# Start-up order of the attention stage: loads of x, first-batch statistics and normalisation, and the waits around them

A Trainium2 kernel in raw Bass, reviewed for correctness before it was run.

## The reference

~~~python
import numpy as np
import jax
import jax.numpy as jnp
def _softmax(x, axis=-1):
    return jax.nn.softmax(x, axis=axis)
def _gelu(x):
    return jax.nn.gelu(x, approximate=True)
def _silu(x):
    return jax.nn.silu(x)
def _sigmoid(x):
    return jax.nn.sigmoid(x)
def _layernorm(x, axis=-1, eps=1e-05):
    m = jnp.mean(x, axis=axis, keepdims=True)
    v = jnp.var(x, axis=axis, keepdims=True)
    return (x - m) / jnp.sqrt(v + eps)
def _scatter_add(tgt, idx, src, axis=0):
    return tgt.at[idx].add(src)
def _segment_sum(src, seg, n):
    return jax.ops.segment_sum(src, seg, n)
kernel_name = 'mk_xattn_ffn_d2_seqx_r4_18616d'
def setup_inputs(seed: int=0):
    np.random.seed(seed)
    _w = jnp.asarray
    def _rec_inputs():
        import jax
        import jax.numpy as jnp
        _rk = jax.random.key(seed)
        x = 7.22e-05 + 1 * jax.random.normal(jax.random.fold_in(_rk, 1), (32, 100, 256), jnp.float32)
        _lenS = 100 - jax.random.randint(jax.random.fold_in(_rk, 7), (32,), 0, max(1, 100 // 4) + 1, jnp.int32)
        _lenS2 = 361 - jax.random.randint(jax.random.fold_in(_rk, 8), (32,), 0, max(1, 361 // 4) + 1, jnp.int32)
        _ctx_1024P = jax.random.normal(jax.random.fold_in(_rk, 11), (32, 16, 256), jnp.float32)
        _ctx_1024c = jax.random.dirichlet(jax.random.fold_in(_rk, 511), 0.3 * jnp.ones((16,), jnp.float32), (32, 361))
        _ctx_1024t = jnp.einsum('bsk,bkd->bsd', _ctx_1024c, _ctx_1024P)
        _ctx_1024t = _ctx_1024t * jax.lax.rsqrt(jnp.mean(jnp.square(_ctx_1024t)) + 1e-12) * 0.953939
        ctx_1024 = 4.13588e-05 + 0.999923 * (_ctx_1024t + 0.3 * jax.random.normal(jax.random.fold_in(_rk, 611), (32, 361, 256), jnp.float32))
        return (x, ctx_1024)
    x, ctx_1024 = _rec_inputs()
    def _L0_xattn_setup():
        import jax, jax.numpy as jnp
        import numpy as np
        B, LQ, LK, D = (4, 512, 512, 256)
        H = 16
        HD = D // H
        key = jax.random.key(seed)
        ks = jax.random.split(key, 4)
        std = 0.02
        return {'x': jax.random.normal(ks[0], (B, LQ, D), dtype=jnp.float32), 'text_input': jax.random.normal(ks[1], (B, LK, D), dtype=jnp.float32), 'Wq': jax.random.normal(ks[2], (D, D), dtype=jnp.float32) * std, 'bq': jnp.zeros((D,), dtype=jnp.float32), 'Wkv': jax.random.normal(ks[3], (D, 2 * D), dtype=jnp.float32) * std, 'bkv': jnp.zeros((2 * D,), dtype=jnp.float32)}
    _L0_xattn_all = _L0_xattn_setup()
    _L0_xattn_in = {k: v for k, v in _L0_xattn_all.items() if k in ('Wq', 'bq', 'Wkv', 'bkv')}
    del _L0_xattn_all
    def _L0_ffn_setup():
        import jax, jax.numpy as jnp
        import numpy as np
        E, D, F = (8, 256, 1024)
        LN_EPS = 1e-05
        key = jax.random.key(seed)
        k = jax.random.split(key, 8)
        x = jax.random.normal(k[0], (4, 512, D), jnp.float32)
        centroids = jax.random.normal(k[1], (E, D), jnp.float32) * 0.1
        ln_g = jnp.ones((E, D), jnp.float32)
        ln_b = jnp.zeros((E, D), jnp.float32)
        w1 = jax.random.normal(k[2], (E, F, D), jnp.float32) * (1.0 / np.sqrt(D))
        b1 = jnp.zeros((E, F), jnp.float32)
        w2 = jax.random.normal(k[3], (E, D, F), jnp.float32) * (1.0 / np.sqrt(F))
        b2 = jnp.zeros((E, D), jnp.float32)
        return {'input_features': x, 'centroids': centroids, 'ln_g': ln_g, 'ln_b': ln_b, 'w1': w1, 'b1': b1, 'w2': w2, 'b2': b2}
    _L0_ffn_all = _L0_ffn_setup()
    _L0_ffn_in = {k: v for k, v in _L0_ffn_all.items() if k in ('centroids', 'ln_g', 'ln_b', 'w1', 'b1', 'w2', 'b2')}
    del _L0_ffn_all
    def _L1_xattn_setup():
        import jax, jax.numpy as jnp
        import numpy as np
        DIM_Q = 256
        DIM_V = 256
        NUM_HEADS = 8
        LN_EPS = 1e-05
        def _layernorm(x, gamma, beta):
            mu = jnp.mean(x, axis=-1, keepdims=True)
            var = jnp.mean((x - mu) ** 2, axis=-1, keepdims=True)
            return (x - mu) * jax.lax.rsqrt(var + LN_EPS) * gamma + beta
        key = jax.random.key(seed)
        ks = jax.random.split(key, 12)
        B, NQ, NK = (4, 256, 1024)
        s_in = 1.0 / np.sqrt(DIM_Q)
        s_v = 1.0 / np.sqrt(DIM_V)
        return {'Q': jax.random.normal(ks[0], (B, NQ, DIM_Q), dtype=jnp.float32), 'K': jax.random.normal(ks[1], (B, NK, DIM_Q), dtype=jnp.float32), 'Wq': jax.random.uniform(ks[2], (DIM_V, DIM_Q), jnp.float32, -s_in, s_in), 'bq': jax.random.uniform(ks[3], (DIM_V,), jnp.float32, -s_in, s_in), 'Wk': jax.random.uniform(ks[4], (DIM_V, DIM_Q), jnp.float32, -s_in, s_in), 'bk': jax.random.uniform(ks[5], (DIM_V,), jnp.float32, -s_in, s_in), 'Wv': jax.random.uniform(ks[6], (DIM_V, DIM_Q), jnp.float32, -s_in, s_in), 'bv': jax.random.uniform(ks[7], (DIM_V,), jnp.float32, -s_in, s_in), 'Wo': jax.random.uniform(ks[8], (DIM_V, DIM_V), jnp.float32, -s_v, s_v), 'bo': jax.random.uniform(ks[9], (DIM_V,), jnp.float32, -s_v, s_v), 'g0': jnp.ones((DIM_V,), jnp.float32), 'b0': jnp.zeros((DIM_V,), jnp.float32), 'g1': jnp.ones((DIM_V,), jnp.float32), 'b1': jnp.zeros((DIM_V,), jnp.float32)}
    _L1_xattn_all = _L1_xattn_setup()
    _L1_xattn_in = {k: v for k, v in _L1_xattn_all.items() if k in ('Wq', 'bq', 'Wk', 'bk', 'Wv', 'bv', 'Wo', 'bo', 'g0', 'b0', 'g1', 'b1')}
    del _L1_xattn_all
    def _L1_ffn_setup():
        import jax, jax.numpy as jnp
        import numpy as np
        TOP_K = 2
        EPS = 1e-09
        key = jax.random.key(seed)
        ks = jax.random.split(key, 6)
        B, T, D, H, E = (4, 512, 256, 512, 8)
        x = jax.random.normal(ks[0], (B, T, D), dtype=jnp.float32)
        Wg = jax.random.normal(ks[1], (E, D), dtype=jnp.float32) * 0.02
        W1 = jax.random.normal(ks[2], (E, 2 * H, D), dtype=jnp.float32) * 0.02
        b1 = jax.random.normal(ks[3], (E, 2 * H), dtype=jnp.float32) * 0.02
        Wo = jax.random.normal(ks[4], (D, H), dtype=jnp.float32) * 0.02
        bo = jax.random.normal(ks[5], (D,), dtype=jnp.float32) * 0.02
        return {'x': x, 'Wg': Wg, 'W1': W1, 'b1': b1, 'Wo': Wo, 'bo': bo}
    _L1_ffn_all = _L1_ffn_setup()
    _L1_ffn_in = {k: v for k, v in _L1_ffn_all.items() if k in ('Wg', 'W1', 'b1', 'Wo', 'bo')}
    del _L1_ffn_all
    return {'x': x, 'ctx_1024': ctx_1024, 'L0_xattn_Wq': _L0_xattn_in['Wq'], 'L0_xattn_bq': _L0_xattn_in['bq'], 'L0_xattn_Wkv': _L0_xattn_in['Wkv'], 'L0_xattn_bkv': _L0_xattn_in['bkv'], 'L0_ffn_centroids': _L0_ffn_in['centroids'], 'L0_ffn_ln_g': _L0_ffn_in['ln_g'], 'L0_ffn_ln_b': _L0_ffn_in['ln_b'], 'L0_ffn_w1': _L0_ffn_in['w1'], 'L0_ffn_b1': _L0_ffn_in['b1'], 'L0_ffn_w2': _L0_ffn_in['w2'], 'L0_ffn_b2': _L0_ffn_in['b2'], 'L1_xattn_Wq': _L1_xattn_in['Wq'], 'L1_xattn_bq': _L1_xattn_in['bq'], 'L1_xattn_Wk': _L1_xattn_in['Wk'], 'L1_xattn_bk': _L1_xattn_in['bk'], 'L1_xattn_Wv': _L1_xattn_in['Wv'], 'L1_xattn_bv': _L1_xattn_in['bv'], 'L1_xattn_Wo': _L1_xattn_in['Wo'], 'L1_xattn_bo': _L1_xattn_in['bo'], 'L1_xattn_g0': _L1_xattn_in['g0'], 'L1_xattn_b0': _L1_xattn_in['b0'], 'L1_xattn_g1': _L1_xattn_in['g1'], 'L1_xattn_b1': _L1_xattn_in['b1'], 'L1_ffn_Wg': _L1_ffn_in['Wg'], 'L1_ffn_W1': _L1_ffn_in['W1'], 'L1_ffn_b1': _L1_ffn_in['b1'], 'L1_ffn_Wo': _L1_ffn_in['Wo'], 'L1_ffn_bo': _L1_ffn_in['bo']}
def reference(x, ctx_1024, L0_xattn_Wq, L0_xattn_bq, L0_xattn_Wkv, L0_xattn_bkv, L0_ffn_centroids, L0_ffn_ln_g, L0_ffn_ln_b, L0_ffn_w1, L0_ffn_b1, L0_ffn_w2, L0_ffn_b2, L1_xattn_Wq, L1_xattn_bq, L1_xattn_Wk, L1_xattn_bk, L1_xattn_Wv, L1_xattn_bv, L1_xattn_Wo, L1_xattn_bo, L1_xattn_g0, L1_xattn_b0, L1_xattn_g1, L1_xattn_b1, L1_ffn_Wg, L1_ffn_W1, L1_ffn_b1, L1_ffn_Wo, L1_ffn_bo):
    import jax
    import jax.numpy as jnp
    def _L0_xattn_ref(x, text_input, Wq, bq, Wkv, bkv):
        import jax, jax.numpy as jnp
        import numpy as np
        B, LQ, LK, D = (4, 512, 512, 256)
        H = 16
        HD = D // H
        b, lq, d = x.shape
        lk = text_input.shape[1]
        Q = x @ Wq + bq
        KV = text_input @ Wkv + bkv
        K, V = jnp.split(KV, 2, axis=-1)
        Q = Q.reshape(b, lq, H, HD)
        K = K.reshape(b, lk, H, HD)
        V = V.reshape(b, lk, H, HD)
        scale = 1.0 / jnp.sqrt(jnp.asarray(HD, dtype=Q.dtype))
        scores = jnp.einsum('bqhd,bkhd->bhqk', Q, K) * scale
        attn = jax.nn.softmax(scores, axis=-1)
        out = jnp.einsum('bhqk,bkhd->bqhd', attn, V)
        return out.reshape(b, lq, d)
    def _L0_ffn_ref(input_features, centroids, ln_g, ln_b, w1, b1, w2, b2):
        import jax, jax.numpy as jnp
        import numpy as np
        E, D, F = (8, 256, 1024)
        LN_EPS = 1e-05
        x = input_features.reshape(-1, D)
        aff = jax.lax.stop_gradient(x) @ centroids.T
        assign = jnp.argmax(aff, axis=1)
        onehot = jax.nn.one_hot(assign, E, dtype=x.dtype)
        mu = jnp.mean(x, axis=-1, keepdims=True)
        var = jnp.mean((x - mu) ** 2, axis=-1, keepdims=True)
        xhat = (x - mu) * jax.lax.rsqrt(var + LN_EPS)
        xn = xhat[None, :, :] * ln_g[:, None, :] + ln_b[:, None, :]
        h = jax.nn.relu(jnp.einsum('etd,efd->etf', xn, w1) + b1[:, None, :])
        y = x[None, :, :] + jnp.einsum('etf,edf->etd', h, w2) + b2[:, None, :]
        alpha = jax.nn.sigmoid(x @ centroids.T)
        a = alpha.T[:, :, None]
        gated = a * y + (1.0 - a) * x[None, :, :]
        out = jnp.einsum('te,etd->td', onehot, gated)
        return out.reshape(input_features.shape)
    def _L1_xattn_ref(Q, K, Wq, bq, Wk, bk, Wv, bv, Wo, bo, g0, b0, g1, b1):
        import jax, jax.numpy as jnp
        import numpy as np
        DIM_Q = 256
        DIM_V = 256
        NUM_HEADS = 8
        LN_EPS = 1e-05
        def _layernorm(x, gamma, beta):
            mu = jnp.mean(x, axis=-1, keepdims=True)
            var = jnp.mean((x - mu) ** 2, axis=-1, keepdims=True)
            return (x - mu) * jax.lax.rsqrt(var + LN_EPS) * gamma + beta
        B, NQ, _ = Q.shape
        NK = K.shape[1]
        H = NUM_HEADS
        dh = DIM_V // H
        q = Q @ Wq.T + bq
        k = K @ Wk.T + bk
        v = K @ Wv.T + bv
        qh = q.reshape(B, NQ, H, dh)
        kh = k.reshape(B, NK, H, dh)
        vh = v.reshape(B, NK, H, dh)
        scores = jnp.einsum('bqhd,bkhd->bhqk', qh, kh) / np.sqrt(DIM_V).astype(np.float32)
        A = jax.nn.softmax(scores, axis=-1)
        oh = qh + jnp.einsum('bhqk,bkhd->bqhd', A, vh)
        O = oh.reshape(B, NQ, DIM_V)
        O = _layernorm(O, g0, b0)
        O = O + jax.nn.relu(O @ Wo.T + bo)
        O = _layernorm(O, g1, b1)
        return O
    def _L1_ffn_ref(x, Wg, W1, b1, Wo, bo):
        import jax, jax.numpy as jnp
        import numpy as np
        TOP_K = 2
        EPS = 1e-09
        E = Wg.shape[0]
        gate_logits = jnp.einsum('btd,ed->bte', x, Wg)
        gate_scores = jax.nn.softmax(gate_logits, axis=-1)
        topk_val, topk_idx = jax.lax.top_k(gate_scores, TOP_K)
        topk_val = topk_val / (topk_val.sum(axis=-1, keepdims=True) + EPS)
        comb = (jax.nn.one_hot(topk_idx, E, dtype=x.dtype) * topk_val[..., None]).sum(axis=-2)
        out = jnp.zeros_like(x)
        for e in range(E):
            h = jnp.einsum('btd,hd->bth', x, W1[e]) + b1[e]
            a, b = jnp.split(h, 2, axis=-1)
            g = a * jax.nn.sigmoid(b)
            eo = jnp.einsum('bth,dh->btd', g, Wo) + bo
            out = out + eo * comb[..., e:e + 1]
        return out
    x = x + _L0_xattn_ref(_layernorm(x, axis=-1), ctx_1024, L0_xattn_Wq, L0_xattn_bq, L0_xattn_Wkv, L0_xattn_bkv)
    x = x + _L0_ffn_ref(_layernorm(x, axis=-1), L0_ffn_centroids, L0_ffn_ln_g, L0_ffn_ln_b, L0_ffn_w1, L0_ffn_b1, L0_ffn_w2, L0_ffn_b2)
    x = x + _L1_xattn_ref(_layernorm(x, axis=-1), ctx_1024, L1_xattn_Wq, L1_xattn_bq, L1_xattn_Wk, L1_xattn_bk, L1_xattn_Wv, L1_xattn_bv, L1_xattn_Wo, L1_xattn_bo, L1_xattn_g0, L1_xattn_b0, L1_xattn_g1, L1_xattn_b1)
    x = x + _L1_ffn_ref(_layernorm(x, axis=-1), L1_ffn_Wg, L1_ffn_W1, L1_ffn_b1, L1_ffn_Wo, L1_ffn_bo)
    return x
_drawn_inputs = setup_inputs
def setup_inputs(seed=0):
    import zlib
    import numpy as np
    out = dict(_drawn_inputs(seed))
    spreads = {'L0_xattn_bq': (0.0, 0.509),
     'L0_xattn_bkv': (0.0, 0.1),
     'L0_ffn_ln_g': (1.0, 0.2),
     'L0_ffn_ln_b': (0.0, 0.276),
     'L0_ffn_b1': (0.0, 0.274),
     'L0_ffn_b2': (0.0, 0.1),
     'L1_xattn_g0': (1.0, 0.2),
     'L1_xattn_b0': (0.0, 0.1),
     'L1_xattn_g1': (1.0, 0.2),
     'L1_xattn_b1': (0.0, 0.1)}
    factors = {'L0_xattn_Wq': 2.819,
     'L1_xattn_Wk': 6.525,
     'L1_xattn_bk': 64.0,
     'L1_xattn_bo': 5.473,
     'L1_ffn_Wg': 2.957,
     'L1_ffn_b1': 37.882,
     'L1_ffn_bo': 6.379}
    for name, (base, spread) in spreads.items():
        noise = np.random.default_rng([zlib.crc32(name.encode()), seed]).standard_normal(out[name].shape)
        drawn = base * np.exp(spread * noise) if base else spread * noise
        out[name] = jnp.asarray(drawn.astype(out[name].dtype))
    for name, factor in factors.items():
        out[name] = (out[name] * factor).astype(out[name].dtype)
    return out
~~~

## The kernel before

This version passed the check below.

Parts that the change does not touch are left out, as marked.

~~~python
from contextlib import ExitStack
import concourse.bass as bass
from concourse import mybir
ALU = mybir.AluOpType
ACT = mybir.ActivationFunctionType
F32 = mybir.dt.float32
BF16 = mybir.dt.bfloat16
F32R = mybir.dt.float32r
I32 = mybir.dt.int32
AX_X = mybir.AxisListType.X
NB, LQ, LK, D = 32, 100, 361, 256
DC = D // 128
LKP = LK + LK % 2
KTILES = [(0, 121), (121, 120), (241, 120)]
E = 8
F = 1024
FC = F // 128
GH = F // 2
TOK = NB * LQ
FLAT = TOK // 128
LN_EPS = 1e-5
def slot_tiles(pairs):
# ... lines 23 to 25 left out
NTMAX = 64
EARLY, LISTED = 4, 1
KEPT = {"before": [LQ, LQ], "ones": [128, 128], "run": [128, E, NB], "pref": [LQ, E], "tile_no": [128, NTMAX],
        "tok_no": [LQ, 1], "ident": [128, 128]}
class Batch:
# ... lines 31 to 37 left out
    def plus(self, k):
        q = self.p + k
        return Batch(self.r + q // 2, q % 2, self.low + k)
def fixed(b):
    return Batch(b // 2, b % 2, b)
LOOP_FROM, LOOP_TO = 4, NB - 4
ROWS = 32
GROUPS = 128 // ROWS
def run_steps(engine, step):
    def peeled(t):
        step(fixed(t + 2).plus(-2), 0 <= t + 1 < NB, t + 2 < NB, 0 <= t < NB, 0 <= t - 1 < NB)
    for t in range(-1, LOOP_FROM):
        peeled(t)
# ... lines 51 to 55 left out
def stage_semaphore(nc, sems, name):
    sems.append(nc.alloc_semaphore(name=name))
# ... lines 58 to 72 left out
def attention(nc, layer, t, env):
    H = 16 if layer == 0 else 8
    HD = D // H
    HT = ROWS // HD
    PER = DC * HT
    VW = 32 if layer == 0 else 64
    HG = 128 // VW
    NG = H // HG
    NP = H // 2
    NS = 3
    AHEAD = 5 + layer
    SCALE = 0.25 if layer == 0 else 1.0 / 16.0
    LAG = 2 * layer
    RC = layer * DC
    X = env["X"]
# ... lines 88 to 94 left out
    POS = {head_at(pos): pos for pos in range(H)}
    sems = []
    with ExitStack() as ctx:
        def sb(name, shape, dt=F32):
            return ctx.enter_context(nc.sbuf_tensor(tag + name, shape, dt))
        def sem(name):
            return stage_semaphore(nc, sems, tag + name)
# ... lines 102 to 121 left out
        QM = [sb(f"QM{p}", [128, DC, HT, LQ], F32R) for p in range(2)]
        QL = sb("QL", [128, DC, HT, LQ], F32R)
        KF = sb("KF", [128, DC, LKP])
        KT = [sb(f"KT{p}", [128, DC, LKP], F32R) for p in range(2)]
        KL = [sb(f"KL{p}", [128, DC, LKP], F32R) for p in range(2)]
        V = [sb(f"V{p}", [128, 3, H, VW]) for p in range(2)]
# ... lines 128 to 130 left out
        MXM = sb("MXM", [128, DC, HT, LQ], BF16) if layer == 0 else mxT[:].unsqueeze(2)
        Pr = sb("Pr", [128, 3, H * LQ])
        wk, wv = (Pr[:, k, 0:DC * D].rearrange("p (c d) -> p c d", c=DC) for k in range(2))
        avs = sb("avs", [128, NG, LQ])
        oT = avs
        rs = sb("rs", [LQ, H])
        o = sb("o", [LQ, D])
        st = sb("st", [LQ, 6])
        NL = 2 if layer == 0 else 4
        APPLIED = (0, 1) if layer == 0 else (0, 3)
        mv = [sb(f"mv{k}", [LQ, 2]) for k in range(NL)]
        ve = [sb(f"ve{k}", [LQ, 1]) for k in range(NL)]
        rstd = [sb(f"rstd{k}", [LQ, 2 if layer == 0 and k == 1 else 1]) for k in range(NL)]
        nmr = [sb(f"nmr{k}", [LQ, 1]) for k in range(NL)]
        if layer == 0:
            xp = sb("xp", [LQ, D])
            var2 = sb("var2", [LQ, 1])
            rstd2 = sb("rstd2", [LQ, 1])
        keep = sb("keep", [LQ, D])
        rows = sb("rows", [128, DC, E])
        if layer == 1:
            wo = sb("wo", [128, DC, D])
            g0b, b0b, g1b, b1b, bob = (sb(n, [LQ, D]) for n in ("g0b", "b0b", "g1b", "b1b", "bob"))
            qtok = [sb(f"qtok{p}", [LQ, D]) for p in range(2)]
            o1 = sb("o1", [LQ, D])
            o2 = sb("o2", [LQ, D])
            o3 = sb("o3", [LQ, D])
            yg = [sb(f"yg{p}", [LQ, D]) for p in range(2)]
            gidx = [sb(f"gidx{p}", [LQ, 1], I32) for p in range(2)]
        ST = ctx.enter_context(nc.psum_tensor(tag + "ST", [128, GROUPS, 512], F32))
        SM = ctx.enter_context(nc.psum_tensor(tag + "SM", [128, 2, 512], F32))
        M0 = ctx.enter_context(nc.psum_tensor(tag + "M0", [128, 512], F32))
        M1 = ctx.enter_context(nc.psum_tensor(tag + "M1", [128, 512], F32))
        wk_loaded = sem("wk_loaded")
        wv_loaded = sem("wv_loaded")
        first_low = sem("first_low")
        w_high = sem("w_high")
        w_split = sem("w_split")
        ch_ready = sem("ch_ready")
        cl_ready = sem("cl_ready")
        AFF = (RC + DC) * LQ
        loaded = sem("loaded")
        rest_loaded = sem("rest_loaded")
        xp_ready = sem("xp_ready")
        x_loaded = sem("x_loaded")
        x_rest_loaded = sem("x_rest_loaded")
        ct_loaded = [sem(f"ct_loaded{p}") for p in range(2)]
        pads_set = sem("pads_set")
        xh_ready = sem("xh_ready")
        xT_ps = sem("xT_ps")
        xT_sb = sem("xT_sb")
        q_ps = sem("q_ps")
        k_ps = sem("k_ps")
        v_ps = sem("v_ps")
        qf_ready = sem("qf_ready")
        q_hi_ready = sem("q_hi_ready")
        q_lo_ready = sem("q_lo_ready")
        ql_ready = sem("ql_ready")
        kt_ready = sem("kt_ready")
        kl_ready = sem("kl_ready")
        qm_ready = sem("qm_ready")
        k_evac = sem("k_evac")
        v_evac = sem("v_evac")
        qtok_ready = sem("qtok_ready")
        qtok_used = sem("qtok_used")
        sm_ps = sem("sm_ps")
        max_done = sem("max_done")
        mxr_ready = sem("mxr_ready")
        mxT_ps = sem("mxT_ps")
        mxT_ready = sem("mxT_ready")
        mxm_ready = sem("mxm_ready")
        st_ps = sem("st_ps")
        exp_done = sem("exp_done")
        av_ps = sem("av_ps")
        avs_copied = sem("avs_copied")
        avt_ps = sem("avt_ps")
        norm_read = sem("norm_read")
        var_ready = [sem(f"var_ready{k}") for k in range(NL)]
        rstd_ready = [sem(f"rstd_ready{k}") for k in range(NL)]
        nmr_ready = [sem(f"nmr_ready{k}") for k in range(NL)]
        var2_ready = sem("var2_ready")
        rstd2_ready = sem("rstd2_ready")
        attended_ready = sem("attended_ready")
        x_done = sem("x_done")
        qtok_biased = sem("qtok_biased")
        bias_ready = sem("bias_ready")
        keep_ready = sem("keep_ready")
        keep_stored = sem("keep_stored")
        x_stored = sem("x_stored")
        w1_loaded = sem("w1_loaded")
        dve_own = [sem(f"dve_own{k}") for k in range(3)]
        dve_turns = sem("dve_turns")
        pool_turns = env["pool_turns"]
        o1_ready = sem("o1_ready")
        o3_ready = sem("o3_ready")
        x3_ready = sem("x3_ready")
        oT_ps = sem("oT_ps")
        oT_sb = sem("oT_sb")
        wo_ps = sem("wo_ps")
        wo_used = sem("wo_used")
        yg_loaded = [sem(f"yg_loaded{p}") for p in range(2)]
        x2_done = sem("x2_done")
        gidx_ready = sem("gidx_ready")
        first = [(bq, t["bq"]), (bk, t["bk"]), (ident, t["ident"]), (wq, t["wq"])]
        if layer == 0:
            first += [(mask, t["mask"])]
        rest = [(bvb, t["bv"].partition_broadcast(LQ)), (rows, t["rows"])]
        if layer == 0:
            rest += [(env["kept"][n], t[n]) for n in KEPT]
        if layer == 1:
            rest += [(wo, t["wo"])]
            rest += [(w, t[n].partition_broadcast(LQ))
                     for w, n in ((g0b, "g0"), (b0b, "b0"), (g1b, "g1"), (b1b, "b1"), (bob, "bo"))]
        FIRST_LOADED = 16 * len(first)
        REST_LOADED = 16 * len(rest)
        block = ctx.enter_context(nc.Block())
        @block.sync
        def _(sp):
            def load(b):
                if b.low >= 2:
                    sp.wait_ge(cl_ready, b.count(1, -1))
                if b.low == 2:
                    sp.wait_ge(first_low, 1)
                sp.dma_start(ct[b.p][:], t["ctx"][bass.ds(b.at, 1)].rearrange("o p c k -> p (o c) k")
                             ).then_inc(ct_loaded[b.p], 16)
            def store(b):
                sp.wait_ge(keep_ready, b.count(1, 1))
                sp.dma_start(t["keep"][bass.ds(b.at * LQ, LQ), :], keep[:]).then_inc(keep_stored, 16)
                if layer == 1:
                    sp.wait_ge(x3_ready, b.count(1, 1))
                    sp.dma_start(t["x_rows"][bass.ds(b.at * LQ, LQ), :],
                                 X[0:LQ, bass.ds(b.at, 1), :].rearrange("q o d -> q (o d)")).then_inc(x_stored, 16)
            sp.dma_start(wk, t["wk"]).then_inc(wk_loaded, 16)
            load(fixed(0))
            sp.dma_start(wv, t["wv"]).then_inc(wv_loaded, 16)
            if layer == 0:
                sp.dma_start(X[0:LQ, 0:4], t["x"][0:4].rearrange("b q d -> q b d")).then_inc(x_loaded, 16)
            for dst, src in first:
                sp.dma_start(dst[:], src).then_inc(loaded, 16)
            load(fixed(1))
            for dst, src in rest:
                sp.dma_start(dst[:], src).then_inc(rest_loaded, 16)
            if layer == 0:
                sp.dma_start(X[0:LQ, 4:NB], t["x"][4:NB].rearrange("b q d -> q b d")).then_inc(x_rest_loaded, 16)
            for b in range(2, AHEAD):
                load(fixed(b))
            with sp.Fori(0, E) as i:
                for p in range(2):
                    load(Batch(i, p, p).plus(AHEAD))
                    store(Batch(i, p, p))
                sp.dma_start(env["w1"][:, bass.ds(i, 1)].rearrange("p o c f -> p (o c f)"),
                             t["w1"][:, bass.ds(i, 1)].rearrange("p o c f -> p (o c f)")).then_inc(w1_loaded, 16)
            with sp.Fori(E, (NB - 6) // 2) as i:
                for p in range(2):
                    load(Batch(i, p, p).plus(AHEAD))
                    store(Batch(i, p, p))
            for b in range(NB - 6, NB):
                if b + AHEAD < NB:
                    load(fixed(b + AHEAD))
                store(fixed(b))
            sp.wait_ge(keep_stored, 16 * NB)
            if layer == 1:
                sp.wait_ge(x_stored, 16 * NB)
            sp.wait_ge(w1_loaded, 16 * E)
        @block.tensor
        def _(pe):
            def summed(out, pairs):
                steps = [(c, lhs, rhs) for c in range(DC) for lhs, rhs in pairs]
                for k, (c, lhs, rhs) in enumerate(steps):
                    last = nc.tensor.matmul(out, lhs(c), rhs(c), start=(k == 0), stop=(k == len(steps) - 1))
                return last
            def project_k(b, h):
                def w(weights):
                    return lambda c: weights[:, c, h * 128:(h + 1) * 128]
                def x(context):
                    return lambda c: context[b.p][:, c, :]
                summed(M1[:, 0:LKP], [(w(wkh), x(ch)), (w(wkh), x(cl)), (w(wkl), x(ch))]).then_inc(k_ps, 1)
            def project_v(b, kt, M, c0):
                k0, n = KTILES[kt]
                def x(context):
                    return lambda c: context[b.p][:, c, k0:k0 + n]
                def w(weights):
                    return lambda c: weights[:, c, :]
# ... lines 314 to 420 left out
            def free_m0(nxt, fr):
                if fr:
                    pe.wait_ge(v_evac, nxt.count(2, 2))
                    if layer == 1:
                        pe.wait_ge(qtok_ready, nxt.count(1, 1))
            def start_k(nxt, nxt2, prev, tail):
                pe.wait_ge(v_evac, nxt.count(2, 1))
                if tail:
                    pe.wait_ge(wo_used, prev.count(1, 1))
                first_k(nxt2)
            def step(b, fr, ahead, back, tail):
                nxt, nxt2, prev = b.plus(1), b.plus(2), b.plus(-1)
                def rows_of(*pairs):
                    if fr:
# ... lines 435 to 471 left out
                if ahead:
                    start_k(nxt, nxt2, prev, tail)
                rows_of(*((7,), ())[layer])
                if back:
# ... lines 476 to 480 left out
            pe.wait_ge(first_low, 1)
            first_k(fixed(0))
            pe.wait_ge(w_split, 2)
            pe.wait_ge(loaded, FIRST_LOADED)
            pe.wait_ge(pads_set, 4)
            run_steps(pe, step)
            if layer == 1:
                for b in (NB, NB + 1):
                    pe.wait_ge(wo_used, b)
                    out_transposes(fixed(b), False, True)
                    out_product(fixed(b), False, True)
        @block.scalar
        def _(act):
# ... lines 494 to 581 left out
                    front(b.plus(1))
                if ahead:
                    high_context(b.plus(2))
                if fr:
                    copy_k(b.plus(1), 1)
                if back:
                    max_columns(b)
                if fr:
                    projected(b.plus(1))
                if back:
                    act.wait_ge(av_ps, b.count(1))
                for s in range(NS):
                    if back:
                        n = KTILES[s][1]
                        act.wait_ge(st_ps, b.count(NS, s + 1))
                        nc.scalar.activation(Pr[0:n, s, :].rearrange("p (r q) -> p r q", r=GROUPS),
                                             ST[0:n, :, 0:PER * LQ], ACT.Exp, scale=SCALE).then_inc(exp_done, 1)
                    if fr and s == 0:
                        values_out(b.plus(1))
                    if tail and layer == 0 and s == 1:
                        attended_rows(b.plus(-1))
                    if tail and s == 2:
                        prev = b.plus(-1)
                        copy_out(prev, 0, RC + DC if prev.low >= LAG else DC)
                    if tail and layer == 0 and s == 2:
                        kept(b.plus(-1))
                    if ahead and s == 2:
                        input_rows(b.plus(2))
                if back:
                    act.wait_ge(av_ps, b.count(1, 1))
                    act.wait_ge(avt_ps, b.count(1))
                    nc.scalar.activation(avs[:], M0[:, 0:NG * LQ].rearrange("p (g q) -> p g q", g=NG), ACT.Copy
                                         ).then_inc(avs_copied, 1)
                if ahead:
                    copy_k(b.plus(2), 0)
                if layer == 1 and tail and b.plus(-2).low >= 0:
                    kept(b.plus(-2))
            act.wait_ge(wk_loaded, 16)
            nc.scalar.activation(wkh[:], wk, ACT.Copy).then_inc(w_high, 1)
            high_context(fixed(0))
            act.wait_ge(wv_loaded, 16)
            nc.scalar.activation(wvh[:], wv, ACT.Copy).then_inc(w_high, 1)
            act.wait_ge(loaded, FIRST_LOADED)
            act.wait_ge(pads_set, 4)
            copy_k(fixed(0), 0)
            input_rows(fixed(0))
            run_steps(act, step)
            if layer == 1:
                copy_out(fixed(NB), DC, 2 * DC)
                kept(fixed(NB - 1))
                copy_out(fixed(NB + 1), DC, 2 * DC)
        @block.gpsimd
        def _(pool):
            def wait_apart():
                pool.sem_inc(pool_turns, 1)
            def power(k, b):
                pool.wait_ge(var_ready[k], b.count(1, 1))
                if k in APPLIED:
                    pool.wait_ge(xh_ready if k == 0 else keep_ready, b.count(1))
                n = rstd[k].shape[1]
                nc.gpsimd.tensor_tensor(rstd[k][:], ve[k][:].to_broadcast([LQ, n]), powers[:, 0:n], ALU.pow
                                        ).then_inc(rstd_ready[k], 1)
                if k in APPLIED:
                    pool.wait_ge(rstd_ready[k], b.count(1, 1))
                    wait_apart()
                    if layer == 0 and k == 1:
                        nc.gpsimd.tensor_scalar(var2[:], mv[k][:, 1:2], rstd[k][:, 1:2], LN_EPS, ALU.mult, ALU.add
                                                ).then_inc(var2_ready, 1)
                    nc.gpsimd.tensor_scalar(nmr[k][:], mv[k][:, 0:1], rstd[k][:, 0:1], -1.0, ALU.mult, ALU.mult
                                            ).then_inc(nmr_ready[k], 1)
                if layer == 0 and k == 1:
                    pool.wait_ge(var2_ready, b.count(1, 1))
                    nc.gpsimd.tensor_tensor(rstd2[:], var2[:], powers[:, 0:1], ALU.pow).then_inc(rstd2_ready, 1)
            def xrow(b):
                return X[0:LQ, bass.ds(b.at, 1), :].rearrange("q o d -> q (o d)")
            def value_bias(b):
                if b.low == 0:
                    pool.wait_ge(rest_loaded, REST_LOADED)
                pool.wait_ge(xh_ready, b.count(1, 1))
                wait_apart()
                nc.gpsimd.tensor_tensor(xrow(b), xrow(b), bvb[:], ALU.add).then_inc(bias_ready, 1)
            def attended(b):
                pool.wait_ge(norm_read, b.count(1, 1))
                pool.wait_ge(bias_ready, b.count(1, 1))
                wait_apart()
                nc.gpsimd.tensor_tensor(xrow(b), xrow(b), o[:], ALU.add).then_inc(attended_ready, 1)
            def attended_twice(b):
                pool.wait_ge(xp_ready, b.count(1, 1))
                wait_apart()
                nc.gpsimd.tensor_tensor(xrow(b), xrow(b), xp[:], ALU.add).then_inc(x_done, 1)
# ... lines 672 to 728 left out
            def step(b, fr, ahead, back, tail):
                nxt, nxt2, prev, prev2 = b.plus(1), b.plus(2), b.plus(-1), b.plus(-2)
                ends = layer == 1 and tail and prev2.low >= 0
                if back and layer == 0:
                    masked_max(b)
                if ends:
                    power(2, prev2)
                if tail and layer == 0:
                    attended(prev)
                if tail and layer == 0:
                    power(1, prev)
                if tail and layer == 1:
                    power(1, prev)
                if fr:
                    low_parts(nxt)
                if ahead and layer == 1:
                    if tail:
                        pool.wait_ge(o1_ready, prev.count(1, 1))
                    low_context(nxt2)
                if ends:
                    residual1(prev2)
                if ahead:
                    power(0, nxt2)
                if ahead and layer == 0:
                    low_context(nxt2)
                if tail and layer == 0:
                    attended_twice(prev)
                if ahead and layer == 1 and nxt2.low + 1 < NB:
                    gather_rows(nxt2.plus(1))
                if fr:
                    masked_low(nxt)
                if ends:
                    power(3, prev2)
                if fr and layer == 0:
                    value_bias(nxt)
                if fr and layer == 1:
                    query_bias(nxt)
                if ahead and layer == 1 and nxt2.low + 1 < NB:
                    gather(nxt2.plus(1))
                if back and layer == 1:
                    queries_added(b)
            if layer == 1:
                for b in range(2):
                    gather_rows(fixed(b))
                    gather(fixed(b))
            nc.gpsimd.memset(powers[:, 0:1], -0.5)
            nc.gpsimd.memset(powers[:, 1:2], -1.0)
            nc.gpsimd.memset(ones_bf[:], 1.0).then_inc(pads_set, 1)
            nc.gpsimd.memset(V[0][:], 0.0).then_inc(pads_set, 1)
            pool.wait_ge(ch_ready, 1)
            nc.gpsimd.tensor_tensor(cl[0][:, 1], ct[0][:, 1], ch[0][:, 1], ALU.subtract).then_inc(cl_ready, 1)
            nc.gpsimd.memset(V[1][:], 0.0).then_inc(pads_set, 1)
            pool.wait_ge(loaded, FIRST_LOADED)
            pool.wait_ge(pads_set, 3)
            for p in range(2):
                nc.gpsimd.memset(V[p][:, :, :, HD:HD + 1], 1.0)
            if layer == 0:
                nc.gpsimd.tensor_copy(mask_bf[:], mask[:])
            nc.gpsimd.tensor_scalar(neg_ident[:], ident[0:LQ, 0:LQ], -1.0 / HD, 0.0, ALU.mult, ALU.add
                                    ).then_inc(pads_set, 1)
            pool.wait_ge(pads_set, 4)
            power(0, fixed(0))
            run_steps(pool, step)
            if layer == 1:
                power(2, fixed(NB - 1))
                residual1(fixed(NB - 1))
                power(3, fixed(NB - 1))
        @block.vector
        def _(dve):
            V_ = nc.vector
            link = Links(dve, dve_own[0])
            def wait_apart():
                dve.sem_inc(dve_turns, 1)
            def norm_stats(k, b, src):
                moments(src)
                variance(k, b)
            def moments(src):
                wait_apart()
                link.counted(V_.bn_stats(st[:], src))
            def variance(k, b):
                link.settled()
                if k in APPLIED:
                    dve.wait_ge(nmr_ready[k], b.count(1))
                wait_apart()
                link(V_.bn_aggr(mv[k][:], st[:]))
                V_.tensor_scalar(ve[k][:], mv[k][:, 1:2], LN_EPS, None, ALU.add).then_inc(var_ready[k], 1)
            def rstd_of(k, b):
                dve.wait_ge(rstd_ready[k], b.count(1, 1))
            def xrow(b):
                return X[0:LQ, bass.ds(b.at, 1), :].rearrange("q o d -> q (o d)")
            def input_stats(b):
                if layer == 1:
                    dve.wait_ge(yg_loaded[b.p], b.r * 16 + 16)
                    V_.scalar_tensor_tensor(xrow(b), yg[b.p][:], env["alpha"][:, bass.ds(b.at, 1)], xrow(b),
                                            ALU.mult, ALU.add).then_inc(x2_done, 1)
                    dve.wait_ge(x2_done, b.count(1, 1))
                norm_stats(0, b, xrow(b))
            def masked_queries(b):
                dve.wait_ge(qf_ready, b.count(1, 1))
                if b.low >= 2:
                    dve.wait_ge(st_ps, b.count(NS, -NS))
                V_.tensor_tensor(
                    QM[b.p][:], qf[:].unsqueeze(2).to_broadcast([128, DC, HT, LQ]),
                    mask[:].unsqueeze(1).unsqueeze(3).to_broadcast([128, DC, HT, LQ]), ALU.mult).then_inc(qm_ready, 1)
            def maxima(b, j):
# ... lines 834 to 870 left out
            def tail1a(b):
                dve.wait_ge(oT_ps, b.count(1))
                dve.wait_ge(wo_used, b.count(1))
                link(scaled(o1[:], 1, o[:], g0b[:]))
            def tail1c(b):
                rstd_of(1, b)
                shifted(o1[:], 1, b0b[:]).then_inc(o1_ready, 1)
                dve.wait_ge(o1_ready, b.count(1, 1))
            def take_product(b, out, routed):
                dve.wait_ge(wo_ps, b.count(1, 1))
                if out:
                    last = V_.tensor_tensor(o2[:], M1[0:LQ, 0:D], bob[:], ALU.add)
                if routed:
                    last = V_.tensor_copy(
                        env["aff"][:, bass.ds(b.plus(-LAG).at, 1), :].rearrange("q o e -> q (o e)"),
                        M1[0:LQ, AFF:AFF + E])
                last.then_inc(wo_used, 1)
            def tail1b(b):
                dve.wait_ge(wo_used, b.count(1, 1))
                link(V_.scalar_tensor_tensor(o2[:], o2[:], 0.0, o1[:], ALU.max, ALU.add))
                norm_stats(2, b, o2[:])
                dve.wait_ge(x3_ready, b.count(1))
                link(scaled(o3[:], 2, o2[:], g1b[:]))
            def end1(b, part):
                if part == 0:
                    rstd_of(2, b)
                    shifted(o3[:], 2, b1b[:]).then_inc(o3_ready, 1)
                else:
                    dve.wait_ge(x3_ready, b.count(1, 1))
                    norm_stats(3, b, xrow(b))
            def step0(b, fr, ahead, back, tail):
                nxt, nxt2, prev = b.plus(1), b.plus(2), b.plus(-1)
                if fr:
                    masked_queries(nxt)
                for j in range(NP):
                    if tail and j == 6:
                        take_product(prev, False, True)
                    if fr:
                        maxima(nxt, j)
                    if tail and j == 0:
                        residual(prev)
                        residual_stats(prev)
                    if ahead and j == 1:
                        moments(xrow(nxt2))
                    if ahead and j == 2:
                        variance(0, nxt2)
                if fr:
                    repeat_max(nxt)
                if back:
                    normalise(b)
            def step1(b, fr, ahead, back, tail):
                nxt, nxt2, prev, prev2 = b.plus(1), b.plus(2), b.plus(-1), b.plus(-2)
                ends = tail and prev2.low >= 0
                if tail:
                    residual(prev)
                    residual_stats(prev)
                for j in range(NP):
                    if fr:
                        maxima(nxt, j)
                    if tail and j == 0:
                        tail1a(prev)
                        tail1c(prev)
                    if ends and j == 2:
                        end1(prev2, 0)
                    if ahead and j == 2:
                        input_stats(nxt2)
                    if tail and j == 2:
                        take_product(prev, True, prev.low >= 2)
                    if ends and j == 2:
                        end1(prev2, 1)
                if fr:
                    repeat_max(nxt)
                if back:
                    normalise(b)
                if tail:
                    tail1b(prev)
            step = (step0, step1)[layer]
            dve.wait_ge(w_high, 1)
            V_.tensor_tensor(wkl[:], wk, wkh[:], ALU.subtract).then_inc(w_split, 1)
            dve.wait_ge(ch_ready, 1)
            V_.tensor_tensor(cl[0][:, 0], ct[0][:, 0], ch[0][:, 0], ALU.subtract).then_inc(first_low, 1)
            dve.wait_ge(loaded, FIRST_LOADED)
            dve.wait_ge(w_high, 2)
            V_.tensor_tensor(wvl[:], wv, wvh[:], ALU.subtract).then_inc(w_split, 1)
            if layer == 0:
                dve.wait_ge(x_loaded, 16)
            input_stats(fixed(0))
            run_dve(dve, step, link, dve_own, OWN_PER_ROUND[layer])
            if layer == 1:
                end1(fixed(NB - 1), 0)
                end1(fixed(NB - 1), 1)
                take_product(fixed(NB), False, True)
                take_product(fixed(NB + 1), False, True)
    end_stage(nc, sems)
def run_dve(dve, step, link, own, per):
    def peeled(t):
        step(fixed(t + 2).plus(-2), 0 <= t + 1 < NB, t + 2 < NB, 0 <= t < NB, 0 <= t - 1 < NB)
    for t in range(-1, LOOP_FROM):
        peeled(t)
    with dve.Fori(LOOP_FROM // 2, LOOP_TO // 2) as i:
        link.sem, link.base, link.n = own[1], (i - LOOP_FROM // 2) * per, 0
        for p in range(2):
            step(Batch(i, p, LOOP_FROM + p), True, True, True, True)
        assert link.n == per, link.n
    link.sem, link.base, link.n = own[2], 0, 0
    for t in range(LOOP_TO, NB + 1):
        peeled(t)
OWN_PER_ROUND = (10, 24)
def routing(nc, layer, t, env):
    NT = (NT0, NT1)[layer]
    tag = f"r{layer}_"
    BE = NB * E
    sems = []
    with ExitStack() as ctx:
        def sb(name, shape, dt=F32):
            return ctx.enter_context(nc.sbuf_tensor(tag + name, shape, dt))
        def sem(name):
            return stage_semaphore(nc, sems, tag + name)
        before, ones, run, pref, tile_no, tok_no, ident = (env["kept"][n] for n in KEPT)
        top = sb("top", [LQ, NB])
        w = sb("w", [LQ, NB, E])
        pr = sb("pr", [LQ, NB, E])
        M = [sb(f"M{k}", [LQ, NB, E]) for k in range(2)]
        MM = sb("MM", [LQ, NB, E])
        pos = sb("pos", [LQ, NB, E])
        tot = sb("tot", [128, E, NB])
        upto = sb("upto", [128, E, NB])
        cmp2 = sb("cmp2", [128, NTMAX, E])
        count = sb("count", [128, E], I32)
        ntile = sb("ntile", [128, E], I32)
# ... lines 1001 to 1029 left out
        PS = ctx.enter_context(nc.psum_tensor(tag + "PS", [128, 4, 512], F32))
# ... lines 1031 to 1046 left out
        AFF = env["aff"]
# ... lines 1048 to 1095 left out
        def _(dve):
            V_ = nc.vector
# ... lines 1098 to 1151 left out
            for k in range(layer + 1):
# ... lines 1153 to 1164 left out
                for half in range(2):
                    H = NB // 2
# ... lines 1167 to 1194 left out
def expert_tiles(nc, t, env):
    NT = NT0
    G = FC
    SECOND = 16 * len(env["second"])
    tag = "e0_"
    sems = []
    with ExitStack() as ctx:
        def sb(name, shape, dt=F32):
            return ctx.enter_context(nc.sbuf_tensor(tag + name, shape, dt))
        def sem(name):
            return stage_semaphore(nc, sems, tag + name)
# ... lines 1206 to 1218 left out
        PX = ctx.enter_context(nc.psum_tensor(tag + "PX", [128, 512], F32))
        PH = ctx.enter_context(nc.psum_tensor(tag + "PH", [128, 2, 2, 4, 128], F32))
        PY = ctx.enter_context(nc.psum_tensor(tag + "PY", [128, 2, 512], F32))
# ... lines 1222 to 1348 left out
        def _(dve):
            V_ = nc.vector
# ... lines 1351 to 1397 left out
def gated_tiles(nc, t, env):
    NT = NT1
    G = GH // 128
    DEEP = 4
    RING = 4
    FIRST = 3
    tag = "g1_"
    sems = []
    with ExitStack() as ctx:
        def sb(name, shape, dt=F32):
            return ctx.enter_context(nc.sbuf_tensor(tag + name, shape, dt))
        def sem(name):
            return stage_semaphore(nc, sems, tag + name)
# ... lines 1411 to 1422 left out
        GR = [w1[:, p, 0, :].rearrange("q (k f) -> q k f", k=2) for p in range(RING)]
# ... lines 1424 to 1427 left out
        PX = ctx.enter_context(nc.psum_tensor(tag + "PX", [128, 512], F32))
        PH = ctx.enter_context(nc.psum_tensor(tag + "PH", [128, 2, 2, 512], F32))
        PT = ctx.enter_context(nc.psum_tensor(tag + "PT", [128, 512], F32))
        PY = ctx.enter_context(nc.psum_tensor(tag + "PY", [128, 2, 512], F32))
# ... lines 1432 to 1459 left out
        SMALL = 16 * len(small)
# ... lines 1461 to 1638 left out
        def _(dve):
            V_ = nc.vector
# ... lines 1641 to 1721 left out
def program(nc, t):
    t["keep"] = nc.dram_tensor("keep_rows", (TOK, D), F32, kind="Internal").ap()
    t["gated"] = nc.dram_tensor("gated_rows", (NT1 * 128, GH), F32, kind="Internal").ap()
    t["x_rows"] = nc.dram_tensor("x_rows", (TOK, D), F32, kind="Internal").ap()
    t["lists"] = nc.dram_tensor("lists", (4, NB, LQ), F32, kind="Internal").ap()
    t["out_rows"] = t["out"].rearrange("b q d -> (b q) d")
    with ExitStack() as ctx:
        def sb(name, shape, dt=F32):
            return ctx.enter_context(nc.sbuf_tensor(name, shape, dt))
        X = sb("X", [128, NB, D])
# ... lines 1732 to 1738 left out
        pool_turns = ctx.enter_context(nc.semaphore("pool_turns"))
# ... lines 1740 to 1744 left out
        for layer in range(2):
            ys = nc.dram_tensor("tile_rows", (NT0 * 128, D), F32, kind="Internal").ap() if layer == 0 else None
# ... lines 1747 to 1752 left out
            with ExitStack() as inner:
                if layer == 0:
                    second = inner.enter_context(nc.sbuf_tensor("w2", [128, E, FC, D], F32))
                    env["second"] = [(second[:, e], mine["w2"][:, e]) for e in range(E)]
                else:
                    second = X[:].rearrange("p b d -> p (b d)").rearrange("p (e f) -> p e f", e=E)
                    env["second"] = [(second, mine["b1"].partition_broadcast(128))]
                    env["high"] = inner.enter_context(nc.sbuf_tensor("w1_high", [128, E, DC, F], F32R))
                    env["low"] = nc.alloc_sbuf_tensor_at("w1_low", [128, E, DC, F], F32R, offset=env["w1_at"])
                    env["split"] = inner.enter_context(nc.semaphore("w1_split"))
                env["second_buf"] = second
                env["second_loaded"] = inner.enter_context(nc.semaphore(f"second_loaded{layer}"))
# ... lines 1765 to 1771 left out
def constants():
# ... lines 1773 to 1778 left out
    return {
# ... lines 1780 to 1782 left out
        "run": np.tile((np.arange(NB) > 0).astype(np.float32), (128, E, 1)),
# ... lines 1784 to 1821 left out
def kernel(**inputs):
# ... lines 1823 to 1828 left out
    t = {n[3:]: nc.dram_tensor(n, v.shape, mybir.dt.from_np(v.dtype), kind="ExternalInput").ap()
         for n, v in arrays.items()}
    t["out"] = nc.dram_tensor("out", (NB, LQ, D), F32, kind="ExternalOutput").ap()
# ... lines 1832 to 1834 left out
~~~

## The change

The attention prologue should begin normalising batch 0 sooner. Row 0 of x gets its own small early DMA with `x_loaded`, and rows 1 to 3 follow under a new semaphore, `x_more_loaded`. The vector engine takes batch 0's statistics before waiting for the constants. Pool computes the first `power(0, ...)` before clearing `V[1]`, and the scalar engine runs `copy_k` and `input_rows` for batch 0 before waiting for all the pads.

~~~diff
--- before.py
+++ after.py
@@ -172,8 +172,9 @@
         loaded = sem("loaded")
         rest_loaded = sem("rest_loaded")
         xp_ready = sem("xp_ready")
         x_loaded = sem("x_loaded")
+        x_more_loaded = sem("x_more_loaded")
         x_rest_loaded = sem("x_rest_loaded")
         ct_loaded = [sem(f"ct_loaded{p}") for p in range(2)]
         pads_set = sem("pads_set")
         xh_ready = sem("xh_ready")
@@ -261,13 +262,15 @@
                     sp.dma_start(t["x_rows"][bass.ds(b.at * LQ, LQ), :],
                                  X[0:LQ, bass.ds(b.at, 1), :].rearrange("q o d -> q (o d)")).then_inc(x_stored, 16)
             sp.dma_start(wk, t["wk"]).then_inc(wk_loaded, 16)
             load(fixed(0))
+            if layer == 0:
+                sp.dma_start(X[0:LQ, 0:1], t["x"][0:1].rearrange("b q d -> q b d")).then_inc(x_loaded, 16)
             sp.dma_start(wv, t["wv"]).then_inc(wv_loaded, 16)
-            if layer == 0:
-                sp.dma_start(X[0:LQ, 0:4], t["x"][0:4].rearrange("b q d -> q b d")).then_inc(x_loaded, 16)
             for dst, src in first:
                 sp.dma_start(dst[:], src).then_inc(loaded, 16)
+            if layer == 0:
+                sp.dma_start(X[0:LQ, 1:4], t["x"][1:4].rearrange("b q d -> q b d")).then_inc(x_more_loaded, 16)
             load(fixed(1))
             for dst, src in rest:
                 sp.dma_start(dst[:], src).then_inc(rest_loaded, 16)
             if layer == 0:
@@ -621,11 +624,11 @@
             high_context(fixed(0))
             act.wait_ge(wv_loaded, 16)
             nc.scalar.activation(wvh[:], wv, ACT.Copy).then_inc(w_high, 1)
             act.wait_ge(loaded, FIRST_LOADED)
-            act.wait_ge(pads_set, 4)
             copy_k(fixed(0), 0)
             input_rows(fixed(0))
+            act.wait_ge(pads_set, 4)
             run_steps(act, step)
             if layer == 1:
                 copy_out(fixed(NB), DC, 2 * DC)
                 kept(fixed(NB - 1))
@@ -776,8 +779,10 @@
             nc.gpsimd.memset(ones_bf[:], 1.0).then_inc(pads_set, 1)
             nc.gpsimd.memset(V[0][:], 0.0).then_inc(pads_set, 1)
             pool.wait_ge(ch_ready, 1)
             nc.gpsimd.tensor_tensor(cl[0][:, 1], ct[0][:, 1], ch[0][:, 1], ALU.subtract).then_inc(cl_ready, 1)
+            pool.wait_ge(pads_set, 1)
+            power(0, fixed(0))
             nc.gpsimd.memset(V[1][:], 0.0).then_inc(pads_set, 1)
             pool.wait_ge(loaded, FIRST_LOADED)
             pool.wait_ge(pads_set, 3)
             for p in range(2):
@@ -786,9 +791,8 @@
                 nc.gpsimd.tensor_copy(mask_bf[:], mask[:])
             nc.gpsimd.tensor_scalar(neg_ident[:], ident[0:LQ, 0:LQ], -1.0 / HD, 0.0, ALU.mult, ALU.add
                                     ).then_inc(pads_set, 1)
             pool.wait_ge(pads_set, 4)
-            power(0, fixed(0))
             run_steps(pool, step)
             if layer == 1:
                 power(2, fixed(NB - 1))
                 residual1(fixed(NB - 1))
@@ -910,8 +914,10 @@
                     if tail and j == 0:
                         residual(prev)
                         residual_stats(prev)
                     if ahead and j == 1:
+                        if nxt2.low == 1:
+                            dve.wait_ge(x_more_loaded, 16)
                         moments(xrow(nxt2))
                     if ahead and j == 2:
                         variance(0, nxt2)
                 if fr:
@@ -948,14 +954,14 @@
             dve.wait_ge(w_high, 1)
             V_.tensor_tensor(wkl[:], wk, wkh[:], ALU.subtract).then_inc(w_split, 1)
             dve.wait_ge(ch_ready, 1)
             V_.tensor_tensor(cl[0][:, 0], ct[0][:, 0], ch[0][:, 0], ALU.subtract).then_inc(first_low, 1)
+            if layer == 0:
+                dve.wait_ge(x_loaded, 16)
+            input_stats(fixed(0))
             dve.wait_ge(loaded, FIRST_LOADED)
             dve.wait_ge(w_high, 2)
             V_.tensor_tensor(wvl[:], wv, wvh[:], ALU.subtract).then_inc(w_split, 1)
-            if layer == 0:
-                dve.wait_ge(x_loaded, 16)
-            input_stats(fixed(0))
             run_dve(dve, step, link, dve_own, OWN_PER_ROUND[layer])
             if layer == 1:
                 end1(fixed(NB - 1), 0)
                 end1(fixed(NB - 1), 1)
~~~

## The check

The check is the build for the chip, then a run in the instruction-level simulator with its race detector on. The run must end, and the outputs must be finite and agree with the reference within bounds. The ways it can end:

A. it passes
B. a data race: two accesses to the same memory (SBUF, PSUM or DRAM) that nothing orders, a PSUM bank conflict among them
C. a semaphore race: a wait that different increments can meet, or an increment or clear that is not ordered with a wait and can change what the wait sees
D. deadlock or hang: instructions wait on each other for ever, whether the build finds the cycle, the simulator stops, or the run times out
E. NaN or inf turns up in an output or on the way
F. wrong values: finite, but they differ from the reference by more than the check allows
G. a read of memory that was never written or still holds another tile's data, or an access out of bounds
H. the build refuses the kernel: no space, an operand or instruction that the hardware rules do not allow, or a check of the builder such as low-precision accumulation
I. the chip stops the program with an error

## The review, before the run

The change only reorders the prologue and splits one DMA. The risks are therefore a lost ordering, a new cyclic wait, or a row of X read before it lands.

**Rows of X, layer 0.** There are now three DMA loads: `X[0:LQ, 0:1]` (`x_loaded`), `X[0:LQ, 1:4]` (`x_more_loaded`) and `X[0:LQ, 4:NB]` (`x_rest_loaded`, unchanged). The byte ranges are disjoint and together cover all 32 batches.
- Batch 0 is first read by `input_stats(fixed(0))`, after `dve.wait_ge(x_loaded, 16)`.
- Batch 1 is first read in the peeled step t = -1. There `fixed(1).plus(-2)` has low = -1, so `nxt2.low` is 1 and `dve.wait_ge(x_more_loaded, 16)` runs before `moments(xrow(nxt2))`.
- Batches 2 and 3 come later on the same engine.
- In the Fori, `nxt2.low` is 6 or 7, so the wait is not emitted there.
- `input_rows` needs the shift and scale from Pool's `power`, which waits for `var_ready`. Its read therefore follows the DVE wait transitively. `value_bias` follows `xh_ready`.
- Layer 1 issues neither DMA and uses `step1`, which has no such wait.

**Pool's early `power(0, fixed(0))`.** It reads `powers`, whose two memsets carry no increment but precede the `ones_bf` memset that raises `pads_set` to 1. `pool.wait_ge(pads_set, 1)` therefore covers them. The code already relies on the same in-order completion for `mask_bf` under count 4. The `ve`/`mv` reads wait on `var_ready[0] >= 1`, and the `xh_ready` wait is for 0. The `pads_set` increments still number four, all from Pool in program order: `ones_bf`, `V[0]`, `V[1]`, `neg_ident`. Waits for 1, 3 and 4 are each met by one definite increment.

**Cycles.**
- Pool now blocks on DVE's `var_ready[0]` before it finishes the pads.
- DVE reaches that point after `w_high >= 1`, `ch_ready >= 1` and `x_loaded`. None of these needs `pads_set` 3 or 4.
- In layer 1 DVE also needs `yg_loaded[0]`, and Pool issues both gathers before its memsets.
- SP issues wk, ctx 0, x row 0, wv, the constants and rows 1 to 3 with no wait. Its first wait, in `load(fixed(2))`, needs `cl_ready >= 1` and `first_low`, and both are raised before the new blocking points.
- ACT's `copy_k(fixed(0), 0)` needs PE's `first_k(fixed(0))`, which PE issues before its own `pads_set` wait.
- ACT's `input_rows` needs Pool's power, and Pool needs nothing later from ACT for it. `w_high` reaches 2 before ACT blocks.

**ACT's later `pads_set` wait.** This place deserves the least trust, because the bodies of `copy_k` and `input_rows` are not shown. By their names and operands they use M1, `bk`, X, `rstd` and `nmr`. The pads are `ones_bf`, the V padding, `mask_bf` and `neg_ident`. V is written by `values_out`, inside `run_steps`, which still follows `act.wait_ge(pads_set, 4)`. `bk` stays behind the `loaded` wait.

**Lost transitive order.** `nmr_ready` and `xh_ready` no longer imply `pads_set` 4. PE and ACT keep explicit waits, and Pool has its own order. DVE's use of PE results follows PE's wait. No visible DVE instruction reads a pad tile directly.

**Reuse of small tiles.** `variance(0, 1)` waits for `nmr_ready[0] >= 1` before rewriting `mv[0]` and `ve[0]`. `power(0, 1)` waits for `xh_ready >= 1` before rewriting `rstd[0]`. The sequence of `link` calls is the same, since the `wvl` subtraction uses none, so the counts of 10 and 24 per round hold.

**wk and wv inside Pr.** `wvl` is computed later than before, but PE still waits for `w_split` 2 before any step. The exponentials overwrite Pr only after PE's score products.

**PSUM.** M1 has the same writer and evacuator. The earlier `copy_k` runs while PE is idle or held by its existing waits.

**Resources and numerics.** One semaphore is added per attention stage, about 82 in the larger one, against the 256 on the core, of which some are reserved. There is no new SBUF, and the DMA shapes `[100, 1, 256]` and `[100, 3, 256]` match on both sides. The arithmetic is unchanged.

A 0.89, B 0.04, C 0.01, D 0.02, E 0.005, F 0.01, G 0.01, H 0.01, I 0.005

Forecast: A

## The result

The version passed the check. It also gave the right result on a Trainium2 chip.

## An earlier try

An earlier version of this change failed with a data race:

~~~text
RaceCondition: Single-core race (core 0)
READ(a0_powers) without proper synchronization with prior op WRITE(a0_powers) which is Pool instruction #5, but this READ is only synchronized with Pool instructions through #4.
Prior Instruction I-3231 :  PL Memset out=[dt.float32@a0_powers_set:[[2, 100], [1, 1]]] mode=Const constant=3204448256 
Current Instruction I-3239 :  PL TensorTensor wait:S[a0_xh_ready]>=0 out=[dt.float32@a0_rstd0_set:[[1, 100], [1, 1]]] in=[dt.float32@a0_ve0_set:[[1, 100], [1, 1]], dt.float32@a0_powers_set:[[2, 100], [1, 1]]] op=AluOpType.pow  update:S[a0_rstd_ready0]++1
~~~

From that version to this one:

~~~diff
--- before.py
+++ after.py
@@ -774,18 +774,19 @@
                 for b in range(2):
                     gather_rows(fixed(b))
                     gather(fixed(b))
             nc.gpsimd.memset(powers[:, 0:1], -0.5)
             nc.gpsimd.memset(powers[:, 1:2], -1.0)
             nc.gpsimd.memset(ones_bf[:], 1.0).then_inc(pads_set, 1)
             nc.gpsimd.memset(V[0][:], 0.0).then_inc(pads_set, 1)
             pool.wait_ge(ch_ready, 1)
             nc.gpsimd.tensor_tensor(cl[0][:, 1], ct[0][:, 1], ch[0][:, 1], ALU.subtract).then_inc(cl_ready, 1)
+            pool.wait_ge(pads_set, 1)
             power(0, fixed(0))
             nc.gpsimd.memset(V[1][:], 0.0).then_inc(pads_set, 1)
             pool.wait_ge(loaded, FIRST_LOADED)
             pool.wait_ge(pads_set, 3)
             for p in range(2):
                 nc.gpsimd.memset(V[p][:, :, :, HD:HD + 1], 1.0)
             if layer == 0:
                 nc.gpsimd.tensor_copy(mask_bf[:], mask[:])
             nc.gpsimd.tensor_scalar(neg_ident[:], ident[0:LQ, 0:LQ], -1.0 / HD, 0.0, ALU.mult, ALU.add
~~~

## Which parts matter

Each of these was run through the same check:

- the change without its part at lines 265 to 270 (from `sp.dma_start(wv, t["wv"]).then_inc(wv_loaded, 16)`) of the kernel before: deadlocked ("DeadlockException: Deadlock detected! / simulate(): machine quiescent with 22 timeline(s) still parked — deadlock: /   core 0 I-2615: parked on SemWait { wait: SyncWait { sync_type: semaphore, id: 150, ant_name: Some("a0_nmr_ready0"), wait_mode: sem_ge_imm, wait_value: Some(2), wait_reg: None }, receive_overhead_ns: 8 }")
- the change without its part at lines 625 to 780 (from `act.wait_ge(pads_set, 4)`) of the kernel before: deadlocked ("DeadlockException: Deadlock detected! / simulate(): machine quiescent with 43 timeline(s) still parked — deadlock: /   core 0 I-224: parked on DeviceAcquire { device: Engine { engine: PE, component: WAIT_STAGE }, role: OTHER, parts: DeviceParts { mask: 65535, mode: 0 } }")
- the change without its part at lines 952 to 957 (from `dve.wait_ge(loaded, FIRST_LOADED)`) of the kernel before: passed the check

## Why

**Pool's early power.** The riskiest line is `power(0, fixed(0))`, now above the clearing of `V[1]`. It reads `powers`, which two memsets fill without an increment of their own. The next memset, `nc.gpsimd.memset(ones_bf[:], 1.0).then_inc(pads_set, 1)`, raises `pads_set` to 1, and the new `pool.wait_ge(pads_set, 1)` waits for it.

The earlier try shows what happens without that wait. The checker reported `READ(a0_powers) without proper synchronization with prior op WRITE(a0_powers)`. The prior op is a Pool memset with constant 3204448256, the bits of -0.5, so it is the first `powers` memset.

Before the change, the waits for 3 and 4 stood above the power and covered it. The move lost that cover. The `xh_ready` wait does not help, because for batch 0 its value is 0. The DVE statistics behind `var_ready` do not depend on `powers` either. One added line turned the race into a pass.

**A producer for each new wait.** DVE waits for `x_more_loaded` before `moments(xrow(nxt2))` when `nxt2.low == 1`. Its only increment is in the SP part at lines 265 to 270. With that part left out, DVE stops in the peeled step t = -1. Batch 1's `variance` comes later in DVE's code, so it never raises `var_ready` to 2. Pool's `power(0, ...)` for batch 1 then never raises `nmr_ready0` to 2, which is the value on which the tool found a waiter parked.

**One power, neither zero nor two.** The part at lines 625 to 780 holds ACT's moved wait and Pool's early power, but not the deletion of the old power, which was line 790. Left out alone, it appears to leave no power for batch 0 at all, so nothing raises `nmr_ready[0]` to 1. That reading follows from the line numbers. The tool message names only a PE wait stage, so the run does not prove that the early position itself is needed.

**No cycle.** In DVE's code, `input_stats(fixed(0))` stands after waits for `w_high` 1, `ch_ready` 1 and, in layer 0, `x_loaded` 16. Pool's early power waits for that DVE result before the last two pad increments. None of DVE's visible waits there needs those pads. PE calls `first_k(fixed(0))` before its own `pads_set` wait, and ACT's `copy_k` and `input_rows` come before ACT's wait.

DVE's own move at lines 952 to 957 is not needed for correctness, since the change passed without it. The old DVE position also closes no cycle, because it adds only `loaded` and `w_high` 2.

**Rows of X.** Three disjoint DMAs cover batches 0, 1 to 3 and 4 to 31. A separate semaphore matters: with both early DMAs on `x_loaded`, a wait for 16 could be met by partial completions of both. That slip was not run.

**Not settled.** The bodies of `copy_k` and `input_rows` are left out, so their independence from the pads rests on the passing run. ACT's move on its own, and the early power with ACT's old wait, were not run. Nothing shown measures the time saved.

## On a chip

The version gave the right result on a Trainium2 chip, which is one observation and does not cover every DMA and engine timing. On the Trainium skill's GPSIMD page, consecutive Pool instructions are not a barrier between the Q7 cores, though each core handles its own 16 partitions in order. By the race report `powers` is written and read on the same 100 partitions, and the read now stands behind the completion increment of the later `ones_bf` memset; the `powers` memsets themselves carry none.

## The review in hindsight

The forecast was right. The deciding step was the one on Pool's early power: the two `powers` memsets "carry no increment but precede the `ones_bf` memset that raises `pads_set` to 1", so `pool.wait_ge(pads_set, 1)` covers them. That is exactly the line that separates the earlier, racing try from this version.

The tracing of `x_more_loaded` to the peeled step, where `low` is -1 and `nxt2.low` is 1, was also right, as was the finding that Pool's new wait on DVE closes no cycle. The run without DVE's move shows that DVE's new order there is not what keeps the kernel correct, a point the review did not raise.

The ranking does not point at the earlier slip, though less trust in code that is not shown was sound. The review gave the least trust to ACT's later `pads_set` wait, because two bodies are left out. The slip that had actually occurred was at the Pool power, where a read moved above the waits for 3 and 4 that used to cover it. The review closed that point correctly but did not mark it as the place where a single missing line decides the result.

## What to carry to other kernels

When an instruction moves up past a wait, list everything that wait used to cover, including writes on the same engine that carry no increment. Here a Pool read of a Pool memset raced until a wait on a later Pool increment was added. When a load is split under a new semaphore, find the single increment behind each new wait, and keep separate semaphores for DMAs in flight together whose completions are waited for separately, in line with the Trainium skill's DMA page. When a call moves, check that its insertion and its deletion leave exactly one.
